# TensorE schedule between the layer-1 score matmuls and the first token-row transposes: one score batch split in two, filler matmuls and their waits removed

A Trainium2 kernel in raw Bass, reviewed for correctness before it was run.

## The reference

~~~python
import numpy as np
import jax
import jax.numpy as jnp
def _softmax(x, axis=-1):
    return jax.nn.softmax(x, axis=axis)
def _gelu(x):
    return jax.nn.gelu(x, approximate=True)
def _silu(x):
    return jax.nn.silu(x)
def _sigmoid(x):
    return jax.nn.sigmoid(x)
def _layernorm(x, axis=-1, eps=1e-05):
    m = jnp.mean(x, axis=axis, keepdims=True)
    v = jnp.var(x, axis=axis, keepdims=True)
    return (x - m) / jnp.sqrt(v + eps)
def _scatter_add(tgt, idx, src, axis=0):
    return tgt.at[idx].add(src)
def _segment_sum(src, seg, n):
    return jax.ops.segment_sum(src, seg, n)
kernel_name = 'mk_xattn_ffn_d2_seqx_r8_1c0767'
def setup_inputs(seed: int=0):
    np.random.seed(seed)
    _w = jnp.asarray
    def _rec_inputs():
        import jax
        import jax.numpy as jnp
        _rk = jax.random.key(seed)
        x = -7.109e-05 + 0.9999 * jax.random.normal(jax.random.fold_in(_rk, 1), (4, 256, 256), jnp.float32)
        _lenS = 256 - jax.random.randint(jax.random.fold_in(_rk, 7), (4,), 0, max(1, 256 // 4) + 1, jnp.int32)
        _lenS2 = 256 - jax.random.randint(jax.random.fold_in(_rk, 8), (4,), 0, max(1, 256 // 4) + 1, jnp.int32)
        _ctx_512P = jax.random.normal(jax.random.fold_in(_rk, 11), (4, 16, 64), jnp.float32)
        _ctx_512c = jax.random.dirichlet(jax.random.fold_in(_rk, 511), 0.3 * jnp.ones((16,), jnp.float32), (4, 256))
        _ctx_512t = jnp.einsum('bsk,bkd->bsd', _ctx_512c, _ctx_512P)
        _ctx_512t = _ctx_512t * jax.lax.rsqrt(jnp.mean(jnp.square(_ctx_512t)) + 1e-12) * 0.953939
        ctx_512 = 2.81802e-05 + 1.00001 * (_ctx_512t + 0.3 * jax.random.normal(jax.random.fold_in(_rk, 611), (4, 256, 64), jnp.float32))
        _validS = jnp.arange(256)[None, :] < _lenS[:, None]
        _validS2 = jnp.arange(256)[None, :] < _lenS2[:, None]
        _causal = jnp.tril(jnp.ones((256, 256), dtype=bool))
        mask_SxS2_bk1 = jnp.broadcast_to(_validS2[0:1, :], (256, 256))
        mask_BxS2_bf0 = jnp.logical_not(jnp.ones((4, 256), dtype=bool))
        return (x, ctx_512, mask_SxS2_bk1, mask_BxS2_bf0)
    x, ctx_512, mask_SxS2_bk1, mask_BxS2_bf0 = _rec_inputs()
    def _L0_xattn_setup():
        import jax, jax.numpy as jnp
        import numpy as np
        EPS = 1e-06
        IMAGE_DIMS = 256
        key = jax.random.key(seed)
        k1, k2, k3 = jax.random.split(key, 3)
        B, I, J, D = (16, 256, 256, 64)
        p = jax.random.normal(k1, (B, I, J), dtype=jnp.float32)
        k_v = jax.random.normal(k2, (B, J, D), dtype=jnp.float32)
        W_k = jax.random.normal(k3, (D, D), dtype=jnp.float32) * (1.0 / np.sqrt(D))
        b_k = jnp.zeros((D,), dtype=jnp.float32)
        ln_gamma = jnp.ones((J,), dtype=jnp.float32)
        ln_beta = jnp.zeros((J,), dtype=jnp.float32)
        return {'p': p, 'k_v': k_v, 'W_k': W_k, 'b_k': b_k, 'ln_gamma': ln_gamma, 'ln_beta': ln_beta}
    _L0_xattn_all = _L0_xattn_setup()
    _L0_xattn_in = {k: v for k, v in _L0_xattn_all.items() if k in ('W_k', 'b_k', 'ln_gamma', 'ln_beta')}
    del _L0_xattn_all
    def _L0_ffn_setup():
        import jax, jax.numpy as jnp
        import numpy as np
        from jax import lax
        DIM = 256
        E = 8
        K = 2
        RANK = 32
        CAP_FACTOR = 1.25
        def gelu(x):
            return jax.nn.gelu(x, approximate=False)
        def _moe_forward(x, gate_w, w1, b1, w2, b2, wd, wu, sw1, sb1, sw2, sb2, swd, swu):
            B, S, D = x.shape
            T = B * S
            cap = max(1, int(T * CAP_FACTOR / E))
            xt = x.reshape(T, D)
            logits = xt @ gate_w
            probs_full = jax.nn.softmax(logits, axis=-1)
            top_p, top_i = lax.top_k(probs_full, K)
            out = jnp.zeros_like(xt)
            for k in range(K):
                e = top_i[:, k]
                w = top_p[:, k]
                onehot = jax.nn.one_hot(e, E, dtype=jnp.int32)
                pos_all = jnp.cumsum(onehot, axis=0) - 1
                pos = jnp.take_along_axis(pos_all, e[:, None], axis=1)[:, 0]
                keep = pos < cap
                pos_c = jnp.where(keep, pos, cap)
                buf = jnp.zeros((E, cap, D), x.dtype).at[e, pos_c].set(xt * keep[:, None].astype(x.dtype), mode='drop')
                h = gelu(jnp.einsum('ecd,edf->ecf', buf, w1) + b1[:, None, :])
                y = jnp.einsum('ecf,efd->ecd', h, w2) + b2[:, None, :]
                a = jnp.einsum('ecr,erd->ecd', gelu(jnp.einsum('ecd,edr->ecr', buf, wd)), wu)
                y = y + a
                tok = y[e, jnp.minimum(pos_c, cap - 1)]
                out = out + tok * keep[:, None].astype(x.dtype) * w[:, None]
            sh = gelu(xt @ sw1 + sb1) @ sw2 + sb2
            sh = sh + gelu(xt @ swd) @ swu
            out = out + 0.2 * sh
            return out.reshape(B, S, D)
        key = jax.random.key(seed)
        ks = jax.random.split(key, 16)
        s = 0.02
        d, h = (DIM, 4 * DIM)
        inp = {'x': jax.random.normal(ks[0], (4, 256, d), dtype=jnp.float32), 'gate_w': jax.random.normal(ks[1], (d, E), dtype=jnp.float32) * s, 'w1': jax.random.normal(ks[2], (E, d, h), dtype=jnp.float32) * s, 'b1': jnp.zeros((E, h), dtype=jnp.float32), 'w2': jax.random.normal(ks[3], (E, h, d), dtype=jnp.float32) * s, 'b2': jnp.zeros((E, d), dtype=jnp.float32), 'wd': jax.random.normal(ks[4], (E, d, RANK), dtype=jnp.float32) * s, 'wu': jax.random.normal(ks[5], (E, RANK, d), dtype=jnp.float32) * s, 'sw1': jax.random.normal(ks[6], (d, h), dtype=jnp.float32) * s, 'sb1': jnp.zeros((h,), dtype=jnp.float32), 'sw2': jax.random.normal(ks[7], (h, d), dtype=jnp.float32) * s, 'sb2': jnp.zeros((d,), dtype=jnp.float32), 'swd': jax.random.normal(ks[8], (d, RANK), dtype=jnp.float32) * s, 'swu': jax.random.normal(ks[9], (RANK, d), dtype=jnp.float32) * s}
        return inp
    _L0_ffn_all = _L0_ffn_setup()
    _L0_ffn_in = {k: v for k, v in _L0_ffn_all.items() if k in ('gate_w', 'w1', 'b1', 'w2', 'b2', 'wd', 'wu', 'sw1', 'sb1', 'sw2', 'sb2', 'swd', 'swu')}
    del _L0_ffn_all
    def _L1_xattn_setup():
        import jax, jax.numpy as jnp
        import numpy as np
        B, S, H = (8, 256, 64)
        key = jax.random.key(seed)
        kq, kk, kqc, kwq, kwk = jax.random.split(key, 5)
        q = jax.random.normal(kq, (B, S, H), dtype=jnp.float32)
        k = jax.random.normal(kk, (B, S, H), dtype=jnp.float32)
        qc_score = jax.random.uniform(kqc, (B, S, S), dtype=jnp.float32)
        attn_mask = jnp.triu(jnp.ones((S, S), dtype=bool), k=1)
        key_padding_mask = jnp.zeros((B, S), dtype=bool)
        scale = 1.0 / np.sqrt(H)
        Wq = jax.random.normal(kwq, (H, H), dtype=jnp.float32) * scale
        Wk = jax.random.normal(kwk, (H, H), dtype=jnp.float32) * scale
        bq = jnp.zeros((H,), dtype=jnp.float32)
        bk = jnp.zeros((H,), dtype=jnp.float32)
        return {'q': q, 'k': k, 'attn_mask': attn_mask, 'key_padding_mask': key_padding_mask, 'qc_score': qc_score, 'Wq': Wq, 'bq': bq, 'Wk': Wk, 'bk': bk}
    _L1_xattn_all = _L1_xattn_setup()
    _L1_xattn_in = {k: v for k, v in _L1_xattn_all.items() if k in ('Wq', 'bq', 'Wk', 'bk')}
    del _L1_xattn_all
    def _L1_ffn_setup():
        import jax, jax.numpy as jnp
        import numpy as np
        HIDDEN = 256
        INTER = 688
        LUT_SIZE = 16
        def _ghost_linear(x, idx, lut):
            w = lut[idx]
            return jnp.einsum('bsh,oh->bso', x, w)
        key = jax.random.key(seed)
        k_x, k_lut, k_g, k_u, k_d = jax.random.split(key, 5)
        x = jax.random.normal(k_x, (2, 512, HIDDEN), dtype=jnp.float32)
        lut = jax.random.normal(k_lut, (LUT_SIZE,), dtype=jnp.float32) * 0.02
        gate_idx = jax.random.randint(k_g, (INTER, HIDDEN), 0, LUT_SIZE, dtype=jnp.int32)
        up_idx = jax.random.randint(k_u, (INTER, HIDDEN), 0, LUT_SIZE, dtype=jnp.int32)
        down_idx = jax.random.randint(k_d, (HIDDEN, INTER), 0, LUT_SIZE, dtype=jnp.int32)
        return {'x': x, 'lut': lut, 'gate_idx': gate_idx, 'up_idx': up_idx, 'down_idx': down_idx}
    _L1_ffn_all = _L1_ffn_setup()
    _L1_ffn_in = {k: v for k, v in _L1_ffn_all.items() if k in ('lut', 'gate_idx', 'up_idx', 'down_idx')}
    del _L1_ffn_all
    return {'x': x, 'ctx_512': ctx_512, 'mask_SxS2_bk1': mask_SxS2_bk1, 'mask_BxS2_bf0': mask_BxS2_bf0, 'L0_xattn_W_k': _L0_xattn_in['W_k'], 'L0_xattn_b_k': _L0_xattn_in['b_k'], 'L0_xattn_ln_gamma': _L0_xattn_in['ln_gamma'], 'L0_xattn_ln_beta': _L0_xattn_in['ln_beta'], 'L0_ffn_gate_w': _L0_ffn_in['gate_w'], 'L0_ffn_w1': _L0_ffn_in['w1'], 'L0_ffn_b1': _L0_ffn_in['b1'], 'L0_ffn_w2': _L0_ffn_in['w2'], 'L0_ffn_b2': _L0_ffn_in['b2'], 'L0_ffn_wd': _L0_ffn_in['wd'], 'L0_ffn_wu': _L0_ffn_in['wu'], 'L0_ffn_sw1': _L0_ffn_in['sw1'], 'L0_ffn_sb1': _L0_ffn_in['sb1'], 'L0_ffn_sw2': _L0_ffn_in['sw2'], 'L0_ffn_sb2': _L0_ffn_in['sb2'], 'L0_ffn_swd': _L0_ffn_in['swd'], 'L0_ffn_swu': _L0_ffn_in['swu'], 'L1_xattn_Wq': _L1_xattn_in['Wq'], 'L1_xattn_bq': _L1_xattn_in['bq'], 'L1_xattn_Wk': _L1_xattn_in['Wk'], 'L1_xattn_bk': _L1_xattn_in['bk'], 'L1_ffn_lut': _L1_ffn_in['lut'], 'L1_ffn_gate_idx': _L1_ffn_in['gate_idx'], 'L1_ffn_up_idx': _L1_ffn_in['up_idx'], 'L1_ffn_down_idx': _L1_ffn_in['down_idx']}
def reference(x, ctx_512, mask_SxS2_bk1, mask_BxS2_bf0, L0_xattn_W_k, L0_xattn_b_k, L0_xattn_ln_gamma, L0_xattn_ln_beta, L0_ffn_gate_w, L0_ffn_w1, L0_ffn_b1, L0_ffn_w2, L0_ffn_b2, L0_ffn_wd, L0_ffn_wu, L0_ffn_sw1, L0_ffn_sb1, L0_ffn_sw2, L0_ffn_sb2, L0_ffn_swd, L0_ffn_swu, L1_xattn_Wq, L1_xattn_bq, L1_xattn_Wk, L1_xattn_bk, L1_ffn_lut, L1_ffn_gate_idx, L1_ffn_up_idx, L1_ffn_down_idx):
    import jax
    import jax.numpy as jnp
    def _L0_xattn_ref(p, k_v, W_k, b_k, ln_gamma, ln_beta):
        import jax, jax.numpy as jnp
        import numpy as np
        EPS = 1e-06
        IMAGE_DIMS = 256
        kv = k_v @ W_k.T + b_k
        out = jnp.einsum('bij,bjd->bid', p, kv)
        scale = IMAGE_DIMS ** (-0.5)
        sim = jnp.einsum('bid,bjd->bij', out, kv) * scale
        mu = jnp.mean(sim, axis=-1, keepdims=True)
        var = jnp.var(sim, axis=-1, keepdims=True)
        sim = (sim - mu) * jax.lax.rsqrt(var + EPS) * ln_gamma + ln_beta
        attn = jax.nn.softmax(sim, axis=-1)
        return attn
    def _L0_ffn_ref(x, gate_w, w1, b1, w2, b2, wd, wu, sw1, sb1, sw2, sb2, swd, swu):
        import jax, jax.numpy as jnp
        import numpy as np
        from jax import lax
        DIM = 256
        E = 8
        K = 2
        RANK = 32
        CAP_FACTOR = 1.25
        def gelu(x):
            return jax.nn.gelu(x, approximate=False)
        def _moe_forward(x, gate_w, w1, b1, w2, b2, wd, wu, sw1, sb1, sw2, sb2, swd, swu):
            B, S, D = x.shape
            T = B * S
            cap = max(1, int(T * CAP_FACTOR / E))
            xt = x.reshape(T, D)
            logits = xt @ gate_w
            probs_full = jax.nn.softmax(logits, axis=-1)
            top_p, top_i = lax.top_k(probs_full, K)
            out = jnp.zeros_like(xt)
            for k in range(K):
                e = top_i[:, k]
                w = top_p[:, k]
                onehot = jax.nn.one_hot(e, E, dtype=jnp.int32)
                pos_all = jnp.cumsum(onehot, axis=0) - 1
                pos = jnp.take_along_axis(pos_all, e[:, None], axis=1)[:, 0]
                keep = pos < cap
                pos_c = jnp.where(keep, pos, cap)
                buf = jnp.zeros((E, cap, D), x.dtype).at[e, pos_c].set(xt * keep[:, None].astype(x.dtype), mode='drop')
                h = gelu(jnp.einsum('ecd,edf->ecf', buf, w1) + b1[:, None, :])
                y = jnp.einsum('ecf,efd->ecd', h, w2) + b2[:, None, :]
                a = jnp.einsum('ecr,erd->ecd', gelu(jnp.einsum('ecd,edr->ecr', buf, wd)), wu)
                y = y + a
                tok = y[e, jnp.minimum(pos_c, cap - 1)]
                out = out + tok * keep[:, None].astype(x.dtype) * w[:, None]
            sh = gelu(xt @ sw1 + sb1) @ sw2 + sb2
            sh = sh + gelu(xt @ swd) @ swu
            out = out + 0.2 * sh
            return out.reshape(B, S, D)
        return _moe_forward(x, gate_w, w1, b1, w2, b2, wd, wu, sw1, sb1, sw2, sb2, swd, swu)
    def _L1_xattn_ref(q, k, attn_mask, key_padding_mask, qc_score, Wq, bq, Wk, bk):
        import jax, jax.numpy as jnp
        import numpy as np
        B, S, H = (8, 256, 64)
        qp = jnp.einsum('bsh,oh->bso', q, Wq) + bq
        kp = jnp.einsum('bth,oh->bto', k, Wk) + bk
        scaling = jnp.asarray(float(H) ** (-0.5), dtype=qp.dtype)
        scores = jnp.einsum('bsh,bth->bst', qp, kp) * scaling
        scores = scores * qc_score
        mask = attn_mask[None, :, :] | key_padding_mask[:, None, :]
        scores = jnp.where(mask, -jnp.inf, scores)
        return jax.nn.softmax(scores, axis=-1)
    def _L1_ffn_ref(x, lut, gate_idx, up_idx, down_idx):
        import jax, jax.numpy as jnp
        import numpy as np
        HIDDEN = 256
        INTER = 688
        LUT_SIZE = 16
        def _ghost_linear(x, idx, lut):
            w = lut[idx]
            return jnp.einsum('bsh,oh->bso', x, w)
        gate = _ghost_linear(x, gate_idx, lut)
        up = _ghost_linear(x, up_idx, lut)
        h = jax.nn.silu(gate) * up
        return _ghost_linear(h, down_idx, lut)
    x = x + _L0_xattn_ref(_layernorm(x, axis=-1), ctx_512, L0_xattn_W_k, L0_xattn_b_k, L0_xattn_ln_gamma, L0_xattn_ln_beta)
    x = x + _L0_ffn_ref(_layernorm(x, axis=-1), L0_ffn_gate_w, L0_ffn_w1, L0_ffn_b1, L0_ffn_w2, L0_ffn_b2, L0_ffn_wd, L0_ffn_wu, L0_ffn_sw1, L0_ffn_sb1, L0_ffn_sw2, L0_ffn_sb2, L0_ffn_swd, L0_ffn_swu)
    x = x + _L1_xattn_ref(ctx_512, ctx_512, mask_SxS2_bk1, mask_BxS2_bf0, _layernorm(x, axis=-1), L1_xattn_Wq, L1_xattn_bq, L1_xattn_Wk, L1_xattn_bk)
    x = x + _L1_ffn_ref(_layernorm(x, axis=-1), L1_ffn_lut, L1_ffn_gate_idx, L1_ffn_up_idx, L1_ffn_down_idx)
    return x
_drawn_inputs = setup_inputs
def setup_inputs(seed=0):
    import zlib
    import numpy as np
    out = dict(_drawn_inputs(seed))
    spreads = {'L0_xattn_b_k': (0.0, 2.0),
     'L0_xattn_ln_gamma': (1.0, 0.6),
     'L0_xattn_ln_beta': (0.0, 0.8),
     'L0_ffn_b1': (0.0, 0.8),
     'L0_ffn_b2': (0.0, 0.317),
     'L0_ffn_sb1': (0.0, 0.8),
     'L0_ffn_sb2': (0.0, 0.374),
     'L1_xattn_bq': (0.0, 2.0),
     'L1_xattn_bk': (0.0, 2.0)}
    factors = {'ctx_512': 2.878,
     'L0_xattn_W_k': 8.0,
     'L0_ffn_wd': 8.0,
     'L0_ffn_wu': 8.0,
     'L0_ffn_swd': 8.0,
     'L0_ffn_swu': 8.0,
     'L1_xattn_Wq': 2.961,
     'L1_xattn_Wk': 2.982}
    for name, (base, spread) in spreads.items():
        noise = np.random.default_rng([zlib.crc32(name.encode()), seed]).standard_normal(out[name].shape)
        drawn = base * np.exp(spread * noise) if base else spread * noise
        out[name] = jnp.asarray(drawn.astype(out[name].dtype))
    for name, factor in factors.items():
        out[name] = (out[name] * factor).astype(out[name].dtype)
    return out
~~~

## The kernel before

This version passed the check below.

Parts that the change does not touch are left out, as marked.

~~~python
from contextlib import ExitStack
import concourse.bass as bass
from concourse import mybir
F32 = mybir.dt.float32
F32R = mybir.dt.float32r
BF16 = mybir.dt.bfloat16
I32 = mybir.dt.int32
U32 = mybir.dt.uint32
U8 = mybir.dt.uint8
ALU = mybir.AluOpType
ACT = mybir.ActivationFunctionType
AX = mybir.AxisListType
P = 128
B, S, D = 4, 256, 256
NTOK = B * S
T = NTOK // P
HT = T // 2
DK = D // P
H = 64
E, TOPK, RANK = 8, 2, 32
HID = 1024
CAP = int(NTOK * 1.25 / E)
SLOTS = TOPK * CAP
NF = HID // P
STEPS = NF + 1
UNITS = E + 2
UTOK = NTOK // 2
AHEAD = 6
LAG = 2
RING = 3
INTER, LUTN = 688, 16
NG = -(-INTER // P)
LASTG = INTER - (NG - 1) * P
FULL = INTER - LASTG
GATE0, UP0, BOTH0, DOWN0 = 0, DK * FULL, 2 * DK * FULL, 2 * DK * FULL + DK * P
GRING, GLAG = 4, 3
LUTW = DOWN0 + NG * D
JOBS = E
JW = LUTW // JOBS
JOPS = 21
BIG = 1.0e6
LOWEST, HIGHEST = -3.4028235e38, 3.4028235e38
CONSTS = 10
NCH = -(-SLOTS // P)
HT2 = T // 2 * TOPK
MAPW = E * NCH
def program(nc, t):
    ctx = ExitStack()
    with ctx:
        def sb(name, shape, dt=F32):
            return ctx.enter_context(nc.sbuf_tensor(name, shape, dt))
        def sem(name):
            return ctx.enter_context(nc.semaphore(name))
# ... lines 54 to 156 left out
        hb = [ctx.enter_context(nc.psum_tensor(f"hb{i}", [P, 512], F32)) for i in range(RING)]
        yb = [ctx.enter_context(nc.psum_tensor(f"yb{i}", [P, 512], F32)) for i in range(2)]
        tb = [ctx.enter_context(nc.psum_tensor(f"tb{i}", [P, 512], F32)) for i in range(2)]
        rb = ctx.enter_context(nc.psum_tensor("rb", [P, 512], F32))
        down_banks = (rb, yb[0])
        ffn_banks = (hb[0], hb[1], hb[2], yb[1])
        sc_banks = (hb[1], yb[0], hb[2], yb[1])
        lt_banks = (rb, tb[0])
        ct_banks = (rb, tb[1])
        parts = [bank[:, 0:HT * E].rearrange("p (t e) -> p t e", e=E) for bank in ct_banks]
        counts = [bank[:, P:P + HT * TOPK * E] for bank in ct_banks]
# ... lines 168 to 202 left out
        kv_mm = sem("kv_mm")
        kv_sb = sem("kv_sb")
        p_ok = sem("p_ok")
        pT_mm = sem("pT_mm")
# ... lines 207 to 212 left out
        exp_ok = sem("exp_ok")
        xn_ok = sem("xn_ok")
        form_mm = sem("form_mm")
        form_sb = sem("form_sb")
        qk_mm = sem("qk_mm")
        qk_sb = sem("qk_sb")
        sc_mm = sem("sc_mm")
        sc_sb = sem("sc_sb")
        gate_ok = sem("gate_ok")
# ... lines 222 to 293 left out
        def _(sp):
# ... lines 295 to 329 left out
            def keep_rows(half):
                ts = slice(HT * half, HT * half + HT)
                rows = t["xnorm"][UTOK * half:UTOK * half + UTOK, :]
                sp.wait_ge(xn_ok, HT * half + HT)
                sp.dma_start(rows.rearrange("(i p) d -> p i d", p=P), xn[:, ts, :]).then_inc(xn_kept, 16)
            def keep_x(half):
# ... lines 336 to 365 left out
            sp.wait_ge(out_done, 16 * B)
        @block.gpsimd
        def _(gp):
            gp.memset(minus_half[:, :], -0.5).then_inc(consts_ok, 1)
            gp.memset(ident[:, :], 0.0).then_inc(raw_consts, 1)
            gp.memset(before[:, :], 1.0).then_inc(raw_consts, 1)
            gp.memset(blank, 0.0).then_inc(zero_ok, 1)
            gp.wait_ge(raw_consts, 1)
            gp.affine_select(out=ident[:, :], in_=ident[:, :], compare_op=ALU.not_equal, fill=1.0,
                             base=0, pattern=[[-1, P]], channel_multiplier=1).then_inc(ident_ok, 1)
            done = {"vare": 0}
            def powers(stage, b):
                ts = slice(2 * b, 2 * b + 2)
                done["vare"] += 1
                gp.wait_ge(vare_ok, done["vare"])
                gp.tensor_tensor(rstd[:, stage, ts], vare[:, stage, ts], minus_half[:, :], ALU.pow)\
                    .then_inc(rstd_ok[stage], 1)
            def inv_std(stage, b, eps):
                ts = slice(2 * b, 2 * b + 2)
                gp.wait_ge(mv_ok[stage], 2 * b + 2)
                gp.tensor_scalar(vare[:, stage, ts], mv[:, stage, ts, 1], eps, None, ALU.add).then_inc(vare_ok, 1)
                powers(stage, b)
            def inv_sim(b):
                ts = slice(2 * b, 2 * b + 2)
                gp.wait_ge(ssq_ok, 2 * b + 2)
                gp.tensor_scalar(vare[:, 1, ts], ssq[:, ts], 1.0 / S, S * 1e-6 * S * S, ALU.mult, ALU.add)\
                    .then_inc(vare_ok, 1)
                powers(1, b)
            gp.memset(ones[:, :], 1.0).then_inc(consts_ok, 1)
            def count_up(dst, step, n, base=0, lane=0):
                gp.iota(dst, pattern=[[step, n]], base=base, channel_multiplier=lane,
                        allow_small_or_imprecise_dtypes=True).then_inc(consts_ok, 1)
            count_up(expert_no[:, :], 1, E)
            count_up(lane_no[:, :], 1, P)
            count_up(chunk_no[:, :], 1, NCH)
            count_up(spare_row[:, :], P, NCH, base=NTOK, lane=1)
            count_up(token_no[:, :], P, T, base=-NTOK, lane=1)
            count_up(round_at[:, :], CAP, TOPK)
            gp.memset(up_sign[:, :], -1.0).then_inc(raw_consts, 1)
            gp.memset(gate_parts[:, :, :].bitcast(F32), 0.0).then_inc(consts_ok, 1)
            gp.wait_ge(raw_consts, 3)
            gp.affine_select(out=before[:, :], in_=before[:, :], compare_op=ALU.is_gt, fill=0.0,
                             base=0, pattern=[[1, P]], channel_multiplier=-1).then_inc(consts_ok, 1)
            inv_std(0, 0, 1e-5)
            gp.wait_ge(consts_ok, CONSTS)
            gp.wait_ge(zero_ok, 1)
            gp.memset(third_at[0:H, :], 0.0).then_inc(ones_row, 1)
            gp.wait_ge(rstd_ok[0], 1)
            gp.wait_ge(ones_row, 1)
            gp.memset(third_at[H:P, :], 1.0).then_inc(ones_row, 1)
            gp.wait_ge(ones_row, 2)
            gp.memset(low_third[:, :, :], 0.0).then_inc(ones_row, 1)
            gp.wait_ge(ones_row, 3)
            gp.memset(lowrank[H + RANK:P, :].bitcast(F32), 1.0).then_inc(ones_row, 1)
            gp.wait_ge(ones_row, 4)
            gp.memset(up_sign[H + RANK:H + RANK + 1, :], 0.0).then_inc(ones_row, 1)
            gp.wait_ge(ones_row, 5)
            gp.memset(low_third[H + RANK:H + RANK + 1, :, :], 1.0).then_inc(ones_row, 1)
            gp.wait_ge(ones_row, 6)
            inv_std(0, 1, 1e-5)
            def split_lo(j, slot):
                gp.wait_ge(w_hi_ok, j + 1)
                gp.tensor_tensor(w_lo[:, slot, :], raw1[:, slot, :], w_hi[:, slot, :].bitcast(F32), ALU.subtract)\
                    .then_inc(w_lo_ok, 1)
            inv_std(0, 2, 1e-5)
            inv_std(0, 3, 1e-5)
            for b in range(3):
                inv_sim(b)
            inv_std(2, 0, 1e-5)
            inv_std(2, 1, 1e-5)
            inv_sim(3)
            gp.wait_ge(xn_ok, HT)
            for j in range(AHEAD):
                split_lo(j, j)
            inv_std(2, 2, 1e-5)
            inv_std(2, 3, 1e-5)
            def gather(u, turn):
                if u == 1:
                    gp.wait_ge(row_ok, 1)
                    gp.wait_ge(xn_kept, 32)
                    gp.wait_ge(spare_zero, 32)
                if u > 2:
                    gp.wait_ge(xT_mm, u)
                for c in range(3):
                    n = min(P, SLOTS - c * P)
                    gp.indirect_dma_start(xg[0:n, turn, c, :], None, t["xnorm"],
                                          bass.IndirectOffsetOnAxis(ap=row_of[0:n, u - 1, c:c + 1], axis=0))\
                        .then_inc(xg_in[turn], 16)
            acc_third = t["xacc"].rearrange("r (h d) -> (r h) d", d=P)
            def scatter_y(u, turn):
                if u_is(u, 1):
                    gp.wait_ge(third_row_ok, 1)
                else:
                    gp.wait_ge(y_out[0], u * 32 - 32)
                    gp.wait_ge(y_out[1], u * 16 - 16)
                gp.wait_ge(y_read, u * 3 - 1)
                gp.wait_ge(x_kept, 32)
                for c in range(2):
                    gp.indirect_dma_start(t["xacc"], bass.IndirectOffsetOnAxis(ap=row_of[:, u - 1, c:c + 1], axis=0),
                                          ysb[:, c, :], None, compute_op=ALU.add).then_inc(y_out[0], 16)
                gp.wait_ge(y_read, u * 3)
                gp.indirect_dma_start(acc_third, bass.IndirectOffsetOnAxis(ap=third_row[:, u - 1:u], axis=0),
                                      ysb[:, 2, 0:P], None, compute_op=ALU.add).then_inc(y_out[1], 16)
            gather(1, 1)
            gather(2, 0)
            for u in range(1, E + 1):
                if u + 2 <= E:
                    gather(u + 2, u % 2)
                scatter_y(u, u % 2)
            inv_std(3, 0, 1e-5)
            inv_std(3, 1, 1e-5)
            inv_std(4, 0, 1e-5)
            for n in range(B * NG):
                gp.wait_ge(prod_ok, n + 1)
                r = n % GRING
                gp.tensor_tensor(h_lo[:, r, 0:S], product(r), h_hi[:, r, 0:S].bitcast(F32), ALU.subtract)\
                    .then_inc(g_lo_ok, 1)
                if n == 0:
                    inv_std(4, 1, 1e-5)
                elif n == 2:
                    inv_std(3, 2, 1e-5)
                elif n == 5:
                    inv_std(3, 3, 1e-5)
                elif n == 7:
                    inv_std(4, 2, 1e-5)
                elif n == 13:
                    inv_std(4, 3, 1e-5)
        @block.tensor
        def _(pe):
            def keep_busy(n, bank):
                for _ in range(n):
                    pe.matmul(bank[:, S:2 * S], idle_rows[:, 0:P], idle_rows[:, :], start=True, stop=True)
            pe.wait_ge(idle_ok, 1)
            keep_busy(20, yb[1])
            pe.wait_ge(ctx_in, 32)
            def values(half):
                for j in range(HT * half, HT * half + HT):
                    mm = pe.matmul((hb[2], rb)[half][:, j * H:(j + 1) * H],
                                   ctxT[:, j * P:(j + 1) * P], projw[:, :], start=True, stop=True)
                mm.then_inc(kv_mm, 1)
            def project(n):
                pe.wait_ge(ctxc_ok, 2 * n + 2)
                pe.matmul(hb[2 * n][0:H, :], projw[0:H, :], ctxc[:, n * 512:(n + 1) * 512], start=True, stop=True)\
                    .then_inc(kvT_mm, 1)
            def transpose_p(b):
                if b == 0:
                    pe.wait_ge(ident_ok, 1)
                pe.wait_ge(p_ok, 2 * b + 2)
                if b >= 2:
                    pe.wait_ge(pT_sb, b - 1)
                for i in range(2):
                    for k in range(2):
                        mm = pe.transpose(tb[b % 2][:, k * S + i * P:k * S + (i + 1) * P],
                                          xn[:, 2 * b + i, k * P:(k + 1) * P], ident[:, :])
                mm.then_inc(pT_mm, 1)
            def mix(b):
                pe.wait_ge(pT_sb, b + 1)
                pe.wait_ge(kv_sb, b // 2 + 1)
                if b >= 2:
                    pe.wait_ge(outT_sb, b - 1)
                for k in range(2):
                    mm = pe.matmul(yb[b % 2][0:H, 0:S], kv[:, 2 * b + k, :], pT[:, b % 2, k, :],
                                   start=(k == 0), stop=(k == 1))
                mm.then_inc(outT_mm, 1)
            def similar(b):
                pe.wait_ge(outT_sb, b + 1)
                pe.wait_ge(kvT_sb, 1 if b < 2 else 2)
                if b == RING:
                    pe.wait_ge(sm_in, 2)
                for i in range(2):
                    mm = pe.matmul(hb[b % RING][:, i * S:(i + 1) * S], outT[:, b % 2, i * P:(i + 1) * P],
                                   kvT[:, b * S:(b + 1) * S], start=True, stop=True)
                mm.then_inc(sim_mm, 1)
            values(0)
            keep_busy(5, yb[1])
            project(0)
            transpose_p(0)
            values(1)
            mix(0)
            transpose_p(1)
            similar(0)
            mix(1)
            transpose_p(2)
            similar(1)
            pe.wait_ge(qk_in, 16)
            pe.wait_ge(kv_sb, 2)
            pe.matmul(rb[0:H + 1, 0:H + 1], proj_qk[:, 0, :], proj_qk[:, 1, :], start=True, stop=True)\
                .then_inc(form_mm, 1)
            project(1)
            mix(2)
            transpose_p(3)
            similar(2)
            mix(3)
            similar(3)
            pe.wait_ge(pT_sb, B)
            pe.wait_ge(outT_sb, B)
            pe.wait_ge(form_sb, 1)
            for n in range(2):
                pe.matmul(tb[n][0:H + 1, :], qk_form[:, :], ctxT[:, n * 512:(n + 1) * 512],
                          start=True, stop=True).then_inc(qk_mm, 1)
            def score(b):
                if b == 0:
                    pe.wait_ge(sm_in, 4)
                elif b == 2:
                    pe.wait_ge(sm_in, 6)
                pe.wait_ge(qk_sb, b // 2 + 1)
                for i in range(2):
                    mm = pe.matmul(sc_banks[b][:, i * S:(i + 1) * S], qkT[:, b * S + i * P:b * S + (i + 1) * P],
                                   ctxT[:, b * S:(b + 1) * S], start=True, stop=True)
                mm.then_inc(sc_mm, 1)
            def transpose_rows(rows, blocks, width):
                for k in range(DK):
                    for c in range(blocks):
                        n = min(P, width - c * P)
                        mm = pe.transpose(tb[k][:, c * P:c * P + n], rows(c)[0:n, k * P:(k + 1) * P],
                                          ident[0:n, 0:n])
                mm.then_inc(xT_mm, 1)
            def token_rows(half):
                pe.wait_ge(xn_ok, HT * half + HT)
                if half:
                    pe.wait_ge(xT_lo_ok, 1)
                transpose_rows(lambda c: xn[:, HT * half + c, :], HT, UTOK)
            def logits_of(half):
                pe.wait_ge(xT_lo_ok, half + 1)
                for n in range(2 * DK):
                    k, a = n % DK, (xT_hi, xT_lo)[n // DK]
                    mm = pe.matmul(lt_banks[half][:, :], gate_parts[:, k, :], a[:, half, k, :],
                                   start=(n == 0), stop=(n == 3))
                mm.then_inc(logitsT_mm, 1)
            def logits_rows(half):
                pe.wait_ge(logitsT_sb, half + 1)
                pe.wait_ge(both_ok, 1)
                for j in range(HT):
                    at = (HT * half + j) * P
                    mm = pe.matmul(ct_banks[half][:, j * E:(j + 1) * E], logitsT[:, at:at + P], both_parts[:, :],
                                   start=True, stop=True)
                mm.then_inc(logits_mm, 1)
            def count(half):
                pe.wait_ge(onehot_ok, half + 1)
                w = TOPK * E
                t0 = HT * half
                pe.matmul(counts[half], before[:, :], onehot[:, t0:t0 + HT, :, :].rearrange("p t k e -> p (t k e)"),
                          start=True, stop=False, skip_group_check=True)
                last = t0 + HT - 2
                for j in range(last + 1):
                    to = max(j + 1 - t0, 0)
                    src = onehot[:, j, :, :].rearrange("p k e -> p (k e)").unsqueeze(1)
                    mm = pe.matmul(counts[half][:, to * w:], ones[:, :], src.broadcast_to([P, HT - to, w]),
                                   start=False, stop=(j == last), skip_group_check=True)
                mm.then_inc(counts_mm, 1)
            def slot_map(half):
                pe.wait_ge(map_in_ok, half + 1)
                for n in range(HT2):
                    mm = pe.matmul(maps[half], lane_oh[half][:, n, :], map_in[half][:, n, :, :].rearrange("p v m -> p (v m)"),
                                   start=(n == 0), stop=(n == HT2 - 1))
                mm.then_inc(map_mm, 1)
            def third_rows():
                pe.wait_ge(map_read, 2)
                last = map_sum.rearrange("p (n c) -> p n c", c=NCH)[:, :, NCH - 1]
                for half in range(2):
                    mm = pe.matmul(third_map[half * H:(half + 1) * H, :], ident[:, 0:H], last, start=True, stop=True)
                mm.then_inc(third_map_mm, 1)
            score(0)
            score(1)
            pe.wait_ge(qk_sb, 2)
            pe.wait_ge(kv_sb, 2)
            pe.wait_ge(consts_ok, CONSTS)
            pe.wait_ge(xn_ok, 2)
            keep_busy(3, rb)
            token_rows(0)
            score(2)
            score(3)
            pe.wait_ge(gate_ok, 2)
            logits_of(0)
            pe.wait_ge(sm_in, 2 * B)
            def first(g, u, s, shared, turn):
                pe.wait_ge(w_lo_ok, g + 1)
                if u_is(u, 0) and s in (1, 2):
                    pe.wait_ge(sc_sb, 2 * s - 1)
                if s > RING:
                    pe.wait_ge(h32_ok, u * NF + s - RING)
                elif s == RING:
                    if shared:
                        pe.wait_ge(low32_ok, u + 1)
                    else:
                        pe.wait_ge(low_third_ok, u)
                elif not u_is(u, 0):
                    pe.wait_ge(h32_ok, u * NF + s - RING + 1)
                n = columns_of(shared)
                terms = [(w, a, k) for k in range(DK) for w, a in ((w_hi, xT_hi), (w_lo, xT_hi), (w_hi, xT_lo))]
                for i, (w, a, k) in enumerate(terms):
                    mm = pe.matmul(hb[s % RING][:, 0:n], w[:, s, k * P:(k + 1) * P], a[:, turn, k, 0:n],
                                   start=(i == 0), stop=(i == len(terms) - 1))
                mm.then_inc(mm1, 1)
            def second(u, s, shared, turn, loads=None, blocks=None):
                if loads is not None and s % 3 == 0:
                    pe.wait_ge(raw2_in[turn][s // 3], loads)
                if s > 0:
                    pe.wait_ge(h32_ok, u * NF + s)
                else:
                    pe.wait_ge(up_ok, u + 1)
                    pe.wait_ge(low_ok, u + 1)
                for c in blocks or range(blocks_of(shared)):
                    rows = slice(c * P, (c + 1) * P)
                    if s > 0:
                        h, w = hidden(s - 1, shared, turn)[:, rows], raw2[:, turn, s, :]
                    else:
                        h, w = lowrank[:, rows], w_up[:, :]
                    mm = pe.matmul(yb[c // 2][:, (c % 2) * D:(c % 2 + 1) * D], h, w,
                                   start=(s == 0 and c % 2 == 0), stop=(s == STEPS - 1), skip_group_check=True)
                if c == blocks_of(shared) - 1:
                    mm.then_inc(mm2, 1)
            def third_block(u, turn):
                if u_is(u, 1):
                    pe.wait_ge(shared_read, 2)
                else:
                    pe.wait_ge(y_read, u * 3 - 3)
                pe.wait_ge(low_third_ok, u)
                rows = slice(2 * P, SLOTS)
                for s in range(STEPS):
                    for half in range(2):
                        mm = pe.matmul(yb[1][half * H:(half + 1) * H, 0:P],
                                       hidden(s - 1, False, turn)[:, rows] if s > 0 else low_third[:, turn, :],
                                       raw2[:, turn, s, half * P:(half + 1) * P],
                                       start=(s == 0), stop=(s == STEPS - 1), skip_group_check=True)
                mm.then_inc(third_mm, 1)
            def unit(u, turn, shared=False, after_shared=False, rows=None):
                pe.wait_ge(xT_lo_ok, u + 2 if not shared or u else 1)
                loads = (u - turn) * 8 + 16
                for s in range(STEPS):
                    g = u * STEPS + s
                    first(g, u, s, shared, turn)
                    if u_is(u, 0):
                        if s == 3:
                            count(0)
                        elif s == 4:
                            second(u, s - LAG, shared, turn, loads, range(0, 2))
                            token_rows(1)
                        elif s == 5:
                            logits_of(1)
                        elif s == 6:
                            count(1)
                        elif s == 7:
                            slot_map(1)
                        elif s == 8:
                            third_rows()
                    if s == LAG + 1:
                        if after_shared:
                            pe.wait_ge(shared_read, 2)
                        elif u_is(u, 0):
                            pe.wait_ge(sc_sb, B)
                        elif shared:
                            pe.wait_ge(y_read, u * 3 - 3)
                        else:
                            pe.wait_ge(y_read, u * 3 - 4)
                        second(u, 0, shared, turn, loads)
                    if s == 4 and u_is(u, 0):
                        second(u, s - LAG, shared, turn, loads, range(2, 4))
                    elif s > LAG:
                        second(u, s - LAG, shared, turn, loads)
                    elif s < LAG and (not isinstance(u, int) or u > 1):
                        second(u - 1, STEPS + s - LAG, after_shared, 1 - turn)
                        if s == LAG - 1 and not after_shared:
                            third_block(u - 1, 1 - turn)
                    if rows is not None and s == 5:
                        rows(u + 1, 1 - turn)
                    if u_is(u, 0):
                        if s == 0:
                            logits_rows(0)
                        elif s == 5:
                            logits_rows(1)
                        elif s == 6:
                            slot_map(0)
            def expert_rows(u, turn):
                pe.wait_ge(xT_lo_ok, u + 1)
                if u_is(u, 1):
                    pe.wait_ge(third_row_ok, 1)
                if isinstance(u, int):
                    pe.wait_ge(xg_in[turn], 48 * ((u + 1) // 2))
                else:
                    pe.wait_ge(xg_in[turn], (u + turn) * 24)
                transpose_rows(lambda c: xg[:, turn, c, :], 3, SLOTS)
            def shared_rows(u, turn):
                pe.wait_ge(xT_lo_ok, u + 1)
                transpose_rows(lambda c: xn[:, 4 + c, :], 4, UTOK)
            pe.wait_ge(ones_row, 6)
            unit(0, 0, shared=True)
            second(0, STEPS - 2, True, 0)
            expert_rows(1, 1)
            second(0, STEPS - 1, True, 0)
            unit(1, 1, after_shared=True, rows=expert_rows)
            with pe.Fori(2, E - 1, 2) as u:
                unit(u, 0, rows=expert_rows)
                unit(u + 1, 1, rows=expert_rows)
            unit(E, 0, rows=shared_rows)
            unit(E + 1, 1, shared=True)
            def transpose_x3(b):
                pe.wait_ge(x3n_ok, 2 * b + 2)
                if b < 2:
                    pe.wait_ge(xT_lo_ok, E + 3)
                else:
                    pe.wait_ge(x3T_lo, b - 1)
                for i in range(2):
                    for k in range(DK):
                        mm = pe.transpose(tb[b % 2][:, k * S + i * P:k * S + (i + 1) * P],
                                          xn[:, 2 * b + i, k * P:(k + 1) * P], ident[:, :])
                mm.then_inc(x3T_mm, 1)
            def gate_up(b, f):
                n = b * NG + f
                if n < GRING:
                    if n == GRING - 1:
                        pe.wait_ge(shared_read, 4)
                    pe.wait_ge(h32_ok, UNITS * NF)
                    pe.wait_ge(low_ok, UNITS)
                else:
                    pe.wait_ge(prod_ok, n - GRING + 1)
                if f == 0:
                    pe.wait_ge(x3T_lo, b + 1)
                last = f == NG - 1
                for part, first_col in enumerate((BOTH0,) if last else (GATE0, UP0)):
                    terms = [(w, a, k) for k in range(DK)
                             for w, a in ((gw_hi, xT_hi), (gw_lo, xT_hi), (gw_hi, xT_lo))]
                    for i, (w, a, k) in enumerate(terms):
                        at = first_col + (k * P if last else k * FULL + f * P)
                        mm = pe.matmul(ffn_banks[n % GRING][:, part * S:(part + 1) * S], w[:, at:at + P],
                                       a[:, b % 2, k, 0:S], start=(i == 0), stop=(i == len(terms) - 1))
                mm.then_inc(gu_mm, 1)
            def down(b, f):
                n = b * NG + f
                if n == NG:
                    pe.wait_ge(shared_read, 4)
                if f == 0 and b >= 2:
                    pe.wait_ge(x4_ok, b - 1)
                pe.wait_ge(g_lo_ok, n + 1)
                K = P if f < NG - 1 else LASTG
                for i in range(2):
                    for j, (h, w) in enumerate(((h_hi, gw_hi), (h_lo, gw_hi), (h_hi, gw_lo))):
                        at = DOWN0 + f * D
                        mm = pe.matmul(down_banks[b % 2][:, i * D:(i + 1) * D], h[0:K, n % GRING, i * P:(i + 1) * P],
                                       w[0:K, at:at + D], start=(f == 0 and i == 0 and j == 0),
                                       stop=(f == NG - 1 and j == 2), skip_group_check=True)
                mm.then_inc(down_mm, 1)
            for s in range(STEPS - LAG, STEPS - 1):
                second(E + 1, s, True, 1)
            transpose_x3(0)
            second(E + 1, STEPS - 1, True, 1)
            pe.wait_ge(lk, JOBS * JOPS)
            for n in range(B * NG + GLAG):
                if n < B * NG:
                    gate_up(n // NG, n % NG)
                if n >= GLAG:
                    down((n - GLAG) // NG, (n - GLAG) % NG)
                if n % NG == 4 and n // NG + 1 < B:
                    transpose_x3(n // NG + 1)
        @block.scalar
        def _(act):
            def copy(dst, src, scale=1.0):
                return act.activation(dst, src, ACT.Copy, scale=scale)
            def pT_copy(b):
                act.wait_ge(pT_mm, b + 1)
                if b >= 2:
                    act.wait_ge(outT_mm, b - 1)
                copy(pT[:, b % 2, :, :], tb[b % 2][:, :].rearrange("p (k s) -> p k s", k=2)).then_inc(pT_sb, 1)
            def outT_copy(b):
                act.wait_ge(outT_mm, b + 1)
                if b >= 2:
                    act.wait_ge(sim_mm, b - 1)
                copy(outT[:, b % 2, :], yb[b % 2][0:H, 0:S]).then_inc(outT_sb, 1)
            def exps(which, b):
                for i in range(2):
                    tile = 2 * b + i
# ... lines 837 to 851 left out
            def values_copy(half):
                act.wait_ge(kv_mm, half + 1)
                tiles = slice(HT * half, HT * half + HT)
                copy(kv[:, tiles, :], (hb[2], rb)[half][:, :].rearrange("p (t h) -> p t h", h=H)[:, tiles, :])\
                    .then_inc(kv_sb, 1)
            def kvT_copy(n):
                act.wait_ge(kvT_mm, n + 1)
# ... lines 859 to 872 left out
            act.wait_ge(form_mm, 1)
            copy(qk_form[:, :], rb[0:H + 1, 0:H + 1]).then_inc(form_sb, 1)
            kvT_copy(1)
            exps(0, 0)
# ... lines 877 to 883 left out
            def score_copy(b):
                act.wait_ge(sc_mm, b + 1)
                copy(scores[:, 2 * b:2 * b + 2, :], sc_banks[b][:, :].rearrange("p (i s) -> p i s", i=2),
                     scale=float(H) ** -0.5).then_inc(sc_sb, 1)
# ... lines 888 to 898 left out
            for n in range(2):
                act.wait_ge(qk_mm, n + 1)
                copy(qkT[:, n * 512:(n + 1) * 512], tb[n][0:H + 1, :]).then_inc(qk_sb, 1)
            act.wait_ge(gate_in, 16)
            act.wait_ge(consts_ok, CONSTS)
# ... lines 904 to 1014 left out
        def _(dve):
# ... lines 1016 to 1032 left out
            def lookup(job, slot):
                A, Q, C, U = (pick[:, i, :] for i in range(4))
# ... lines 1035 to 1169 left out
            add_probs(0, 1, 2)
            norm_x(2, 0, xn_ok)
            norm_x(2, 1, xn_ok)
            dve.wait_ge(gate_ok, 1)
            dve.tensor_tensor(gate_parts[:, :, E:2 * E], gate_w[:, :, :], gate_parts[:, :, 0:E].bitcast(F32),
# ... lines 1175 to 1283 left out
            def build_mask(b):
                tiles = slice(2 * b, 2 * b + 2)
                dve.wait_ge(mask_in, 32)
                own(dve.tensor_tensor(mask_add[:, tiles, :], mask_u8[:, :, :],
                                      pad_u8[:, b, :].unsqueeze(1).broadcast_to([P, 2, S]), ALU.max))
                own(dve.tensor_reduce(dead[:, tiles], mask_add[:, tiles, :], AX.X, ALU.min))
                own(dve.tensor_scalar(mask_add[:, tiles, :], mask_add[:, tiles, :], -1.0e36, None, ALU.mult))
            def dead_rows():
                own(dve.tensor_scalar(dead[:, :], dead[:, :], 3.0e38, 1.0e10, ALU.mult, ALU.mult))
# ... lines 1293 to 1391 left out
            add_probs(0, 3, 2)
            norm_x(2, 2, xn_ok)
            norm_x(2, 3, xn_ok)
            route(0)
            unit(0, 0, shared=True, extra=unit0_extra)
# ... lines 1397 to 1419 left out
            for n in range(B * NG):
# ... lines 1421 to 1425 left out
                K = P if f < NG - 1 else LASTG
# ... lines 1427 to 1455 left out
def kernel(**inputs):
# ... lines 1457 to 1497 left out
    tensors = {n[:-5]: nc.dram_tensor(n, a.shape, mybir.dt.from_np(a.dtype), kind="ExternalInput").ap()
               for n, a in arrays.items()}
    tensors["xnorm"] = nc.dram_tensor("xnorm_dram", (NTOK + SLOTS, D), F32).ap()
    tensors["xacc"] = nc.dram_tensor("xacc_dram", (NTOK + SLOTS, D), F32).ap()
    tensors["out"] = nc.dram_tensor("out_dram", (B, S, D), F32, kind="ExternalOutput").ap()
# ... lines 1503 to 1505 left out
~~~

## The change

The change removes three filler matmuls that kept TensorE active before the first half of the normalised tokens is transposed, together with the waits around them. `score` gains a `tiles` argument, so batch 1's first query tile runs before `token_rows(0)` and its second runs after, while the other engines split the transposed rows. `sc_mm` is still raised once per batch, when the second tile has completed.

~~~diff
--- before.py
+++ after.py
@@ -562,18 +562,19 @@
             pe.wait_ge(form_sb, 1)
             for n in range(2):
                 pe.matmul(tb[n][0:H + 1, :], qk_form[:, :], ctxT[:, n * 512:(n + 1) * 512],
                           start=True, stop=True).then_inc(qk_mm, 1)
-            def score(b):
+            def score(b, tiles=(0, 1)):
                 if b == 0:
                     pe.wait_ge(sm_in, 4)
                 elif b == 2:
                     pe.wait_ge(sm_in, 6)
                 pe.wait_ge(qk_sb, b // 2 + 1)
-                for i in range(2):
+                for i in tiles:
                     mm = pe.matmul(sc_banks[b][:, i * S:(i + 1) * S], qkT[:, b * S + i * P:b * S + (i + 1) * P],
                                    ctxT[:, b * S:(b + 1) * S], start=True, stop=True)
-                mm.then_inc(sc_mm, 1)
+                if i == 1:
+                    mm.then_inc(sc_mm, 1)
             def transpose_rows(rows, blocks, width):
                 for k in range(DK):
                     for c in range(blocks):
                         n = min(P, width - c * P)
@@ -625,15 +626,12 @@
                 for half in range(2):
                     mm = pe.matmul(third_map[half * H:(half + 1) * H, :], ident[:, 0:H], last, start=True, stop=True)
                 mm.then_inc(third_map_mm, 1)
             score(0)
-            score(1)
-            pe.wait_ge(qk_sb, 2)
-            pe.wait_ge(kv_sb, 2)
+            score(1, (0,))
             pe.wait_ge(consts_ok, CONSTS)
-            pe.wait_ge(xn_ok, 2)
-            keep_busy(3, rb)
             token_rows(0)
+            score(1, (1,))
             score(2)
             score(3)
             pe.wait_ge(gate_ok, 2)
             logits_of(0)
~~~

## The check

The check is the build for the chip, then a run in the instruction-level simulator with its race detector on. The run must end, and the outputs must be finite and agree with the reference within bounds. The ways it can end:

A. it passes
B. a data race: two accesses to the same memory (SBUF, PSUM or DRAM) that nothing orders, a PSUM bank conflict among them
C. a semaphore race: a wait that different increments can meet, or an increment or clear that is not ordered with a wait and can change what the wait sees
D. deadlock or hang: instructions wait on each other for ever, whether the build finds the cycle, the simulator stops, or the run times out
E. NaN or inf turns up in an output or on the way
F. wrong values: finite, but they differ from the reference by more than the check allows
G. a read of memory that was never written or still holds another tile's data, or an access out of bounds
H. the build refuses the kernel: no space, an operand or instruction that the hardware rules do not allow, or a check of the builder such as low-precision accumulation
I. the chip stops the program with an error

## The review, before the run

**Split of `score`.** `score(1, (0,))` ends with `i == 0` and raises nothing. `score(1, (1,))` raises `sc_mm`. Four batches still give four increments, in batch order, so `act.wait_ge(sc_mm, b + 1)` keeps its meaning. Safe.

**Score bank.** `sc_banks[1]` is `yb[0]`. The two tiles write disjoint column halves. The second `start=True` clears written-bits but not data, and nothing accumulates there, so the first half survives. ACT reads the bank only after the second tile. The bank's earlier mix results were released by `pe.wait_ge(outT_sb, B)`. Safe.

**Score operands.** Batch 1 reads `qkT` columns 256 to 511, all from the n = 0 copy. `qk_sb >= 1` is therefore enough for both tiles. `score(2)` and `score(3)` still wait for 2. Safe.

**Bank `rb`.** The removed `kv_sb >= 2` repeats a wait made before the form matmul. `form_sb >= 1` was also taken earlier. `logits_of(0)` starts its own group over the whole bank, so it does not need the filler. Safe.

**`xn`, `ident` and constants.** `token_rows(0)` itself waits for `xn_ok >= HT`, which is 4, so dropping `xn_ok >= 2` loses nothing. `ident_ok` was awaited in `transpose_p(0)`, and the `consts_ok` wait stays. Safe.

**Deadlock.** `sc_mm = 2` now depends on `xn_ok = 4`, and so on ACT's exponentials for batches 0 and 1 and on gpsimd's `inv_std(2, 1)`. ACT would have to block in `score_copy(1)` before `exps(0, 1)`, or before the squares that gpsimd's `inv_sim(2)` waits for (`ssq_ok`), to close a cycle. `score(0)` already waits for batch 1's softmax input (`sm_in >= 4`), so that order is unlikely. gpsimd has no wait on scores in that stretch.

**Banks `tb[0]` and `tb[1]`: the least trusted place.** The two `qk_form` matmuls write `tb[n][0:H + 1, :]`. ACT empties them with `copy(qkT[:, n * 512:(n + 1) * 512], tb[n][0:H + 1, :]).then_inc(qk_sb, 1)`. `transpose_rows` then overwrites `tb[k]` for k = 0 and 1, all 128 partitions and 512 columns.

The old code put `pe.wait_ge(qk_sb, 2)` in front of this. After the change, the strongest `qk_sb` wait before `token_rows(0)` is `b // 2 + 1 = 1`, from `score(0)` and `score(1)`. That frees `tb[0]` only. The k = 1 transposes write `tb[1]` with no direct wait for ACT's second copy. The `qk_sb >= 2` inside `score(2)` comes after the overwrite.

An indirect order could come only through `xn_ok >= 4`. That chain runs from DVE `norm_x(2, 1)` back through `add_probs(0, 1, 2)` to ACT's `exps(0, 1)`. It covers the second qkT copy only if ACT issues that copy before `exps(0, 1)`, or before the squares that gpsimd's `inv_sim(2)` waits for ahead of `inv_std(2, 1)`, and those ACT lines are not shown.

The likelier order is the opposite. The exponentials feed the critical residual path. Batch 1's softmax input needs TensorE only up to `similar(1)`, while the qk matmuls wait behind `similar(3)`, which itself waits for `sm_in >= 2`. With `exps(0, 1)` and the squares for `inv_sim(2)` ahead of the copies, `xn_ok = 4` says nothing about them. `consts_ok` comes from gpsimd and does not help, and `gate_ok` is awaited only later.

In practice the copy probably finishes first, since the normalisation chain after the exponentials is long. A race detector asks for an order, however, not for luck. The Trainium skill's page on PSUM asks for a semaphore guard by bank and quadrant. Here a TensorE write and a ScalarE read share `tb[1]`, at partitions 0 to 64, without one.

**Numerics.** The arithmetic is unchanged. Wrong values would appear only if the race went badly: `qkT` columns 512 to 1023 would hold transposed tokens.

Chances: A 0.29, B 0.62, C 0.02, D 0.03, E 0.005, F 0.02, G 0.005, H 0.005, I 0.005.

Forecast: B

## The result

The version failed with a data race.

~~~text
PsumBankConflict: PSUM bank conflict (core 0): PE WRITE(tb1) and the earlier Activation READ(tb1) both use PSUM bank 6, partitions 0-31, and nothing orders them: the earlier instruction is Activation instruction #30 and engine PE is only synchronized with Activation instructions through #29. Two engines may not access one 2048-byte PSUM bank within the same 32-partition quadrant at the same time, reads included and whether or not their bytes overlap (here partitions 0-64 on Activation and 0-127 on PE): the bank is one single-ported RAM per partition and the hardware does not arbitrate. On trn2 the NEFF runs to completion and NRT reports TRAINIUM_NC_ERROR_TYPE_PSUM_COLLISION (NRT_EXEC_COMPLETED_WITH_ERR, code 1004), a colliding read can return corrupted data and a colliding Activation or DVE write is mostly dropped; measured for every pairing of a PE write, an Activation read or write and a DVE read or write in one block, clean across quadrants and across banks. Order the two with a semaphore wait, or put them on different banks. (neuron-cc's scheduler fences such pairs, in a pass concourse does not run; Tile serializes the accesses to each PSUM bank.)
Prior Instruction I-2253 : ACT Activation wait:S[qk_mm]>=2 out=[dt.float32@qkT_set+512:[[1024, 65], [1, 512]]] in=[dt.float32@tb1_set:[[512, 65], [1, 512]], 0, 1, 0] func=ActivationFunctionType.Copy  update:S[qk_sb]++1
Current Instruction I-710 :  PE Matmult out=[dt.float32@tb1_set:[[512, 128], [1, 128]]] in=[dt.float32@ident_set:[[128, 128], [1, 128]], dt.float32@xn_set+128:[[2048, 128], [1, 128]]] start_tensor_calc=True stop_tensor_calc=True is_transpose=True tile_size=(128, 128) tile_position=(0, 0) 
~~~

## The repair

A later version passed the same check. Against the failing version:

~~~diff
--- before.py
+++ after.py
@@ -622,18 +622,19 @@
                 mm.then_inc(map_mm, 1)
             def third_rows():
                 pe.wait_ge(map_read, 2)
                 last = map_sum.rearrange("p (n c) -> p n c", c=NCH)[:, :, NCH - 1]
                 for half in range(2):
                     mm = pe.matmul(third_map[half * H:(half + 1) * H, :], ident[:, 0:H], last, start=True, stop=True)
                 mm.then_inc(third_map_mm, 1)
             score(0)
             score(1, (0,))
+            pe.wait_ge(qk_sb, 2)
             pe.wait_ge(consts_ok, CONSTS)
             token_rows(0)
             score(1, (1,))
             score(2)
             score(3)
             pe.wait_ge(gate_ok, 2)
             logits_of(0)
             pe.wait_ge(sm_in, 2 * B)
             def first(g, u, s, shared, turn):
~~~

## Why

**The fault.** The `qk_form` matmuls fill two banks, `tb[n][0:H + 1, :]` for n = 0 and 1. ACT empties them in its own loop with `copy(qkT[:, n * 512:(n + 1) * 512], tb[n][0:H + 1, :]).then_inc(qk_sb, 1)`. `token_rows(0)` then calls `transpose_rows`, which uses `tb[k]` for k = 0 and 1 again and writes all 128 partitions. TensorE may start on `tb[1]` only when `qk_sb` is 2.

Before the change, `pe.wait_ge(qk_sb, 2)` stood between the first scores and `token_rows(0)`. The change deleted it together with the filler matmuls.

What remains is the wait inside `score`, `pe.wait_ge(qk_sb, b // 2 + 1)`. For b = 0 it is 0 // 2 + 1 = 1, and for b = 1 it is 1 // 2 + 1 = 1. The first wait for 2 is now in `score(2)`, which is issued after `token_rows(0)`. So `tb[0]` was freed and `tb[1]` was not.

**The message, read against the code.** The prior instruction waits for `qk_mm>=2`, reads 65 partitions of `tb1`, writes `qkT_set+512` and raises `qk_sb`. That is the n = 1 copy.

The current instruction is a transpose into `tb1` from `xn_set+128`. An offset of 128 is tile 0, second half of D, so k = 1 and c = 0. It is the fifth transpose of `token_rows(0)`, after four with k = 0, and the first into `tb[1]`. The four into `tb[0]` drew no complaint, as `qk_sb >= 1` predicts.

PE is ordered behind Activation only through #29, and the copy is #30. So the other route, `xn_ok >= HT` back through DVE to ACT's exponentials, did not cover the copy either. `consts_ok` cannot help: all ten of its increments are on gpsimd, and no line before the tenth waits for ACT.

The clash is more than a shared bank. The transposes write columns that the copy reads, on partitions 0 to 64, so it is also an unordered overwrite of live data.

**The repair.** It adds one line, `pe.wait_ge(qk_sb, 2)`, between `score(1, (0,))` and `token_rows(0)`. TensorE now holds until both copies have finished, so this is a real order and not a silenced check. It can close no cycle through the copies' operands, because both `qk_mm` increments are issued earlier on TensorE.

The split of `score` stays, as does the removal of `kv_sb >= 2`, `xn_ok >= 2` and `keep_busy(3, rb)`. The version passes without those lines, so none of them was part of the fault.

**Not settled.** The runs do not show whether the copy would in fact have finished first. ACT's place for `exps(0, 1)` among the copies is in lines left out. The #29 in the message fits `qk_sb >= 1`, since the loop issues the n = 0 copy just before the n = 1 copy, and it fits exponentials issued before both copies, but the message does not name instruction #29.

## On a chip

It could do harm on a chip if the two accesses met or ran in the wrong order. The Trainium skill's PSUM page says that a TensorE write and a ScalarE read in one bank and quadrant raise a collision error (status 1004) and that the read mostly returns wrong data; by the code, transposes that ran wholly before the copy would instead put token data into `qkT` columns 512 to 1023, which feed the scores of batches 2 and 3. Whether the timing would ever bring this about is not shown.

## The review in hindsight

The review was right in letter, bank and pair of accesses. The deciding step was to evaluate the remaining wait with numbers: "the strongest `qk_sb` wait before `token_rows(0)` is `b // 2 + 1 = 1`", which frees `tb[0]` only, while the wait for 2 in `score(2)` "comes after the overwrite".

It then did not stop at the missing direct wait. It followed the indirect route through `xn_ok >= 4` to ACT's `exps(0, 1)`, said that the route counts only if the second copy precedes those exponentials or the squares that `inv_sim(2)` waits for, and argued from the dependencies of `similar(3)` that it probably does not. The tool's "only synchronized with Activation instructions through #29" agrees that the route did not cover the copy.

Its findings on `kv_sb`, `xn_ok` and the filler matmuls are borne out by the repair, which restores none of them. Its remark that the copy "probably finishes first" in practice was tested by no run.

## What to carry to other kernels

When a wait is deleted, list every buffer it released and find, for each one, the remaining wait that still releases it before the next write. Evaluate waits with computed thresholds: here `b // 2 + 1` gave 1 for both early calls, which freed one of two banks. A wait for the right value that comes after the overwrite does not order that overwrite. For PSUM, judge the order by bank and quadrant, reads included, as the Trainium skill's PSUM page asks.
